# Graph neural network forward pass over edges with segmented scans

A Trainium2 kernel in raw Bass, and a series of changes to it. Each change is traced through the code, then its result is given.

Seven passes walk 100352 padded edges in 98 batches of 1024, two batches per loop turn, with half `s` of each doubled buffer serving alternate batches. In passes 0 to 5 SP loads indices and keep flags, Pool gathers table rows into `G`, PE transposes them into PSUM, DVE runs a segmented scan into `SC`, PE transposes back, and ACT copies the result to `O` and stores it to DRAM. Passes 2 and 3 also run a two-layer edge encoder shared by PE, ACT and DVE, and pass 6 forms running maxima and sums that restart at each segment. Engines are ordered by counting semaphores, several of them primed by DVE increments so that the first batches find their buffers free. Between passes DVE, PE and ACT turn gathered node rows into the next table, and a long setup phase on shared arena columns precedes pass 0.

## The inputs

The reference program's inputs, by name, type and shape:

~~~text
x: float32 [3125, 64]
src: int32 [100000]
dst: int32 [100000]
edge_attr_3: float32 [100000, 3]
edge_weight: float32 [100000]
L0_gnn_W1p: float32 [128, 64]
L0_gnn_b1p: float32 [128]
L0_gnn_W1n: float32 [128, 64]
L0_gnn_b1n: float32 [128]
L0_gnn_W2p: float32 [64, 128]
L0_gnn_b2p: float32 [64]
L0_gnn_W2n: float32 [64, 128]
L0_gnn_b2n: float32 [64]
L2_gnn_W: float32 [64, 64]
L2_gnn_b: float32 [64]
L3_gnn_Wd1: float32 [3, 64]
L3_gnn_bd1: float32 [64]
L3_gnn_g1: float32 [64]
L3_gnn_b1: float32 [64]
L3_gnn_Wd2: float32 [64, 64]
L3_gnn_bd2: float32 [64]
L3_gnn_g2: float32 [64]
L3_gnn_b2: float32 [64]
L3_gnn_W1: float32 [64, 64]
L3_gnn_W2: float32 [64, 64]
L3_gnn_W3: float32 [64, 64]
~~~

## The kernel

This version passes the check below. Parts that the changes do not touch are left out, as marked.

~~~python
import concourse.bass as bass
from concourse import mybir
from contextlib import ExitStack
N_NODES, D = 3125, 64
NP, NT = 125, 25
N_EDGES = 100000
GROUP, CPG = 512, 4
BATCH = 2 * GROUP
NB = -(-N_EDGES // BATCH)
NB += NB % 2
EP = NB * BATCH
HALF = EP // 2
EC = EP // 128
TURNS = NB // 2
FREE = 2
BIG = 1.0e30
EPS = 1e-5
def gnn_kernel(nc, x, src_seq, src_half, dst_pad, dst_prev, w_seq, w_rows, attr, W1pT, b1p, W1nT, b1n,
               W2pT, b2p, W2nT, b2n, L2WT, L2b, Wd1, bd1, g1, b1, Wd2, bd2, g2, b2, W1, W2, W3, out):
    f32, i32, u8 = mybir.dt.float32, mybir.dt.int32, mybir.dt.uint8
    ALU, ACT, AX = mybir.AluOpType, mybir.ActivationFunctionType, mybir.AxisListType
    with ExitStack() as ctx:
        def sb(name, shape, dt=f32):
            return ctx.enter_context(nc.sbuf_tensor(name, shape, dt))
        def sem(name):
            return ctx.enter_context(nc.semaphore(name))
        def dram(name, shape, dt=f32):
            return nc.dram_tensor(name, shape, dt, kind="Internal").ap()
# ... lines 29 to 36 left out
        STARTS = dram("w1_at_starts", (EP + N_NODES, D))
        KEEP = dram("keep_flags", (EP,), u8)
        DENC = dram("encoded_attr", (128, HALF))
        WC = dram("centred_wd1", (3, D))
# ... lines 41 to 74 left out
        LWT = sb("LWT", [D, D])
# ... lines 76 to 89 left out
        zrow = sb("zrow", [1, 192])
        midn = sb("midn", [128, 1], i32)
        midn_f = sb("midn_f", [128, 1])
        midl = sb("midl", [128, 1], i32)
        keep = sb("keep", [128, 2, BATCH], u8)
        wq = sb("wq", [128, EC, 2])
        idx = sb("idx", [128, 2, 8], i32)
        ARENA = 15400
        arena = sb("arena", [128, ARENA])
        top = [0]
        def carve(cols):
            a = arena[:, top[0]:top[0] + cols]
            top[0] += cols
            return a
        def retyped(a, dt):
            return a.bitcast(dt)
        cur_i = retyped(carve(EC), i32)
        prev_i = retyped(carve(EC), i32)
        wr = carve(EC)
        keepf = carve(EC)
        keep8 = retyped(carve(EC // 4), u8)
        wpn = carve(3 * EC).rearrange("p (q e) -> p q e", q=3)
        sc = carve(3 * EC).rearrange("p (q e) -> p q e", q=3)
        qrows = carve(4 * EC).rearrange("p (e q) -> p e q", q=4)
        blast = carve(EC)
        junk = carve(EC)
        brow = carve(EC)
        brow_i = retyped(carve(EC)[0:1, :], i32)
        setup_top = top[0]
        blkrows = retyped(arena[:, 4 * EC + EC // 4:4 * EC + EC // 4 + NT * 128], i32).rearrange("p (t e) -> p t e", t=NT)
        q4n = sb("q4n", [128, NT, 4])
        T3 = sb("T3", [128, 3])
        K3 = sb("K3", [128, 3])
        kmin = sb("kmin", [128, 1])
        krow = sb("krow", [3, 128])
        crow = sb("crow", [3, 129])
        carry = sb("carry", [128, 3])
        top[0] = 0
        G = carve(2 * 8 * 128).rearrange("p (h k w) -> p h k w", h=2, k=8)
        O = carve(2 * 8 * 192)
        SC = carve(2 * BATCH).rearrange("p (h e) -> p h e", h=2)
# ... lines 131 to 146 left out
        PS = ctx.enter_context(nc.psum_tensor("PS", [128, 8, 512], f32))
        def banks(a, n):
            return PS[:, a:a + n, :].rearrange("p b e -> p (b e)")
        loaded = sem("loaded")
        consts = sem("consts")
        inited = sem("inited")
        keep_w = sem("keep_w")
        tails = sem("tails")
        tails_t = sem("tails_t")
        q_ready = sem("q_ready")
        q_w = sem("q_w")
        blk_ready = sem("blk_ready")
        blk_rows = sem("blk_rows")
# ... lines 160 to 164 left out
        deg_sd = sem("deg_sd")
        dwprep = sem("dwprep")
        dwdma = sem("dwdma")
        dwpe = sem("dwpe")
# ... lines 169 to 189 left out
        gathered = [[sem(f"gathered{p}_{i}") for i in range(2)] for p in range(7)]
        weighted = sem("weighted")
        transposed = sem("transposed")
        scanned = sem("scanned")
        back = sem("back")
        evac = sem("evac")
        out_done = [sem(f"out_done{i}") for i in range(2)]
        attr_in = sem("attr_in")
        y_done = sem("y_done")
        yc_ready = sem("yc_ready")
        sq_ready = sem("sq_ready")
        v_ready = sem("v_ready")
        sd_ready = sem("sd_ready")
        rs_ready = sem("rs_ready")
        yn_ready = sem("yn_ready")
        gelu_ready = sem("gelu_ready")
        d_w = sem("d_w")
        l3_in = [sem(f"l3_in{i}") for i in range(2)]
        nbig_ready = sem("nbig_ready")
        hold_ready = sem("hold_ready")
        l_ready = sem("l_ready")
        m_ready = sem("m_ready")
        mcol_ready = sem("mcol_ready")
        dm0_ready = sem("dm0_ready")
# ... lines 214 to 218 left out
        def ready(b):
            return b + 1 + FREE
        def freed(b):
            return b + 1
        WIDTH = [128, 128, D, D, D, D, 128]
        TABLE = [T128, T128, T64, T64, T64, T64, T128]
        STATES = [S128, S128, S64, S64, S64, S64, S192]
        N_LOADS = 31
        def seq_rows(S, w):
            return S[0:EP, :].rearrange("(i u p c) w -> i p u (c w)", u=2, p=128, c=CPG)
        half_rows = S192[0:EP, :].rearrange("(u i p c) w -> i p u (c w)", u=2, p=128, c=CPG)
        starts_rows = STARTS[0:EP, :].rearrange("(u i p c) w -> u i p c w", u=2, p=128, c=CPG)
        def rows_of(p):
            w = 192 if p == 6 else WIDTH[p]
            return rows[0:NP, 0:NT * w].rearrange("p (t w) -> p t w", t=NT)
        def flat(a):
            return a[0:NP].rearrange("p t d -> p (t d)")
        def bc(a, n):
            return a.unsqueeze(2).to_broadcast([a.shape[0], a.shape[1], n])
        groups = [(4 * g, min(4, NT - 4 * g)) for g in range(-(-NT // 4))]
        NG = len(groups)
        block = ctx.enter_context(nc.Block())
        @block.sync
        def _(sp):
            def load(dst, src):
                sp.dma_start(dst, src).then_inc(loaded, 16)
# ... lines 245 to 250 left out
            load(junk, w_seq)
            sp.wait_ge(inited, 1)
            load(Wcat[0:64, :], W1pT)
            load(Wcat[64:128, :], W1nT)
# ... lines 255 to 280 left out
            sp.dma_start(S64[EP:EP + 1, :], zrow[:, 0:64]).then_inc(out_done[1], 16)
            sp.wait_ge(inited, 2)
            sp.wait_ge(out_done[0], 16)
            sp.wait_ge(out_done[1], 16)
            zf = STARTS[0:EP, :].rearrange("(p r) w -> p (r w)", p=128)
            zc = EC * D // 16
            for k in range(16):
                sp.dma_start(zf[:, k * zc:(k + 1) * zc], rows[:, 0:zc]).then_inc(zeroed, 16)
            sp.wait_ge(keep_w, 1)
            sp.dma_start(KEEP.rearrange("(p e) -> p e", p=128), keep8).then_inc(keep_w, 16)
            sp.wait_ge(q_ready, 1)
            sp.dma_start(Q4.rearrange("(p e) q -> p (e q)", p=128), qrows.rearrange("p e q -> p (e q)")).then_inc(q_w, 16)
            sp.wait_ge(dwprep, 1)
            sp.dma_start(WC, Wd1r[:]).then_inc(dwdma, 16)
            sp.wait_ge(dwdma, 96)
            sp.dma_start(Wd1b[0:3, 0:64], WC).then_inc(dwdma, 16)
            sp.dma_start(Wd1b[3:6, 64:128], WC).then_inc(dwdma, 16)
            for p in range(7):
                w = WIDTH[p]
                sp.wait_ge(tab_ready, p + 1)
                sp.dma_start(TABLE[p].rearrange("(p t) w -> p t w", p=NP), tab[0:NP, :, 0:w]).then_inc(tab_w, 16)
                if p == 6:
                    sp.dma_start(T128A.rearrange("(p t) w -> p t w", p=NP), rows_of(0)).then_inc(tab_w, 16)
                    sp.dma_start(W1T.rearrange("(p t) w -> p t w", p=NP), acc[0:NP]).then_inc(tab_w, 16)
                    sp.wait_ge(starts_w, 16 * NT)
                table = src_half if p == 6 else src_seq
                b0 = NB * p
                with sp.Fori(0, TURNS) as n:
                    for s in range(2):
                        b = n * 2 + s
                        sp.wait_ge(transposed, freed(b0 + b))
                        sp.nop(nofuse=True)
                        sp.dma_start(idx[:, s, :], table[bass.ds(b, 1)].rearrange("o p k -> (o p) k")).then_inc(idx_in[s], 16)
                        if p < 6:
                            sp.wait_ge(scanned, freed(b0 + b))
                            sp.nop(nofuse=True)
                            sp.dma_start(keep[:, s, :], KEEP[bass.ds(b * BATCH, BATCH)].partition_broadcast(128)
                                         ).then_inc(keep_in[s], 16)
                        else:
                            sp.wait_ge(m_ready, freed(b))
                            sp.nop(nofuse=True)
                            for u in range(2):
                                sp.dma_start(keep[64 * u:64 * u + 64, s, 0:GROUP],
                                             KEEP[bass.ds(b * GROUP + u * HALF, GROUP)].partition_broadcast(64)
                                             ).then_inc(keep_in[s], 16)
                            for u in range(2):
                                sp.dma_start(Dw[:, s, :, u, :],
                                             starts_rows[u][bass.ds(b, 1)].rearrange("o p c w -> (o p) c w")
                                             ).then_inc(l3_in[s], 16)
                            sp.dma_start(dT[:, s, :], DENC[:, bass.ds(b * GROUP, GROUP)]).then_inc(l3_in[s], 16)
                        if p in (2, 3) and s == 0:
                            j = n + (p - 2) * TURNS
                            sp.wait_ge(y_done, j * 2 + 1)
                            sp.nop(nofuse=True)
                            for u in range(2):
                                sp.dma_start(attr_t[3 * u:3 * u + 3, :],
                                             attr[u][:, bass.ds(j * GROUP, GROUP)]).then_inc(attr_in, 16)
            for s in range(2):
                sp.wait_ge(out_done[s], 16 * (7 * TURNS + 1))
            sp.dma_start(arow[0:NP, :], S192[HALF - 1].partition_broadcast(NP)).then_inc(arow_r, 16)
            sp.wait_ge(fin_ready, 1)
            sp.dma_start(out.rearrange("(p t) d -> p t d", p=NP), xs[0:NP]).then_inc(fin_w, 16)
            sp.wait_ge(fin_w, 16)
        @block.gpsimd
        def _(pool):
            nc.gpsimd.memset(ident[:], 0.0).then_inc(consts, 1)
            nc.gpsimd.iota(nid_i[:], pattern=[[1, NT]], base=0, channel_multiplier=NT).then_inc(consts, 1)
            pool.wait_ge(consts, 2)
            nc.gpsimd.affine_select(out=ident[:], in_=ident[:], compare_op=ALU.not_equal, fill=1.0, base=0,
                                    pattern=[[-1, 128]], channel_multiplier=1).then_inc(consts, 1)
            pool.wait_ge(blk_ready, 1)
            blocks = dst_pad.rearrange("(j k) -> j k", k=128)
            for t in range(NT):
                nc.gpsimd.indirect_dma_start(blkrows[0:NP, t, :], None, blocks,
                                             bass.IndirectOffsetOnAxis(blk_i[0:NP, t:t + 1], 0)).then_inc(blk_rows, 16)
            pool.wait_ge(last_ready, 1)
            pool.wait_ge(q_w, 16)
            for t in range(NT):
                nc.gpsimd.indirect_dma_start(q4n[0:NP, t, :], None, Q4,
                                             bass.IndirectOffsetOnAxis(last_i[0:NP, t:t + 1], 0)).then_inc(q_rows, 16)
            for p in range(7):
                w = WIDTH[p]
                pool.wait_ge(tab_w, 16 * (p + 1) + (32 if p == 6 else 0))
                if p == 6:
                    pool.wait_ge(zeroed, 16 * 16)
                    for t in range(NT):
                        nc.gpsimd.indirect_dma_start(STARTS, bass.IndirectOffsetOnAxis(start_i[0:NP, t:t + 1], 0),
                                                     acc[0:NP, t, :], None).then_inc(starts_w, 16)
                    nc.gpsimd.indirect_dma_start(midw[:, 64:128], None, W1T,
                                                 bass.IndirectOffsetOnAxis(midn[:], 0)).then_inc(mid_r, 16)
                pool.nop(nofuse=True)
                with pool.Fori(0, TURNS) as n:
                    for s in range(2):
                        pool.wait_ge(idx_in[s], n * 16 + 16 * (TURNS * p + 1))
                        pool.nop(nofuse=True)
                        for k in range(8):
                            to = (k % CPG) * 2 + k // CPG if p == 6 else k
                            table = T128A if p == 6 and k < CPG else TABLE[p]
                            nc.gpsimd.indirect_dma_start(G[:, s, to, 0:w], None, table,
                                                         bass.IndirectOffsetOnAxis(idx[:, s, k:k + 1], 0)
                                                         ).then_inc(gathered[p][s], 16)
                for s in range(2):
                    pool.wait_ge(out_done[s], 16 * (TURNS * (p + 1) + 1))
                if p == 0:
                    pool.wait_ge(zeroed, 16 * 16)
                if p == 6:
                    pool.wait_ge(zrow_w, 16)
                dst_rows = rows_of(p)
                for t in range(NT):
# ... lines 390 to 393 left out
        def _(pe):
            pe.wait_ge(tails, 1)
            nc.tensor.matmul(PS[:, 0, :], ones_row[:], brow[0:1, 0:512], start=True, stop=True)
            nc.tensor.matmul(PS[:, 1, 0:EC - 512], ones_row[:], brow[0:1, 512:EC], start=True, stop=True).then_inc(tails_t, 1)
            pe.wait_ge(consts, 3)
            pe.wait_ge(tails, 2)
# ... lines 400 to 402 left out
            nc.tensor.transpose(PS[:, 3, 0:3], crow[:, 0:128], ident[0:3, 0:3]).then_inc(tails_t, 1)
            pe.wait_ge(dwprep, 2)
            nc.tensor.matmul(PS[:, 4, 0:2], Cm[:], bdc[:], start=True, stop=True).then_inc(dwpe, 1)
            def forward(p, b, s, gather_count):
                w = WIDTH[p]
                pe.wait_ge(gathered[p][s], gather_count)
                if p < 2:
                    pe.wait_ge(weighted, b + 1)
                pe.wait_ge(scanned, freed(b))
                pe.nop(nofuse=True)
                T = PS[:, 2 * s:2 * s + 2, :]
                for k in range(8):
                    u, c = k // CPG, k % CPG
                    last = nc.tensor.transpose(T[0:w, u, :].rearrange("p (q c) -> p q c", c=CPG)[:, :, c],
                                               G[:, s, k, 0:w], ident[:])
                last.then_inc(transposed, 1)
            def backward(p, b, s):
                w = WIDTH[p]
                pe.wait_ge(scanned, ready(b))
                pe.wait_ge(evac, freed(b))
                pe.nop(nofuse=True)
                for k in range(8):
                    u, c = k // CPG, k % CPG
                    o = banks(4 + 2 * s, 2)[:, k * w:(k + 1) * w]
                    i = SC[0:w, s, u * GROUP:(u + 1) * GROUP].rearrange("p (q c) -> p q c", c=CPG)[:, :, c]
                    last = nc.tensor.transpose(o, i, ident[0:w, 0:w])
                last.then_inc(back, 1)
            def encode_y(j, layer):
                e = j * 2 + layer
                if layer == 0:
                    pe.wait_ge(attr_in, j * 32 + 32)
                    w_, r_ = Wd1b[:], attr_t[:]
                else:
                    pe.wait_ge(gelu_ready, e)
                    w_, r_ = Wd2b[:], d1[:]
                pe.wait_ge(yc_ready, e + 1)
                nc.tensor.matmul(PS[:, 5, :], w_, r_, start=True, stop=True).then_inc(y_done, 1)
            def encode_var(j, layer):
                pe.wait_ge(sq_ready, j * 2 + (layer + 1))
                nc.tensor.matmul(PS[:, 7, :], Vm[:], sqd[:], start=True, stop=True).then_inc(v_ready, 1)
            def project(k, zw, src, rhs):
                pe.wait_ge(z_ready, k + 1)
                def turn(g):
                    t0, m = groups[g]
                    G0 = NG * k + g
                    for t in range(m):
                        last = nc.tensor.transpose(PS[0:zw, G0 % 2, t * NP:(t + 1) * NP], src[0:NP, t0 + t, 0:zw],
                                                   ident[0:NP, 0:NP])
                    last.then_inc(z_tr, 1)
                turn(0)
                for g, (t0, m) in enumerate(groups):
# ... lines 454 to 458 left out
                    if k == 0:
                        if g >= 2:
                            pe.wait_ge(h1_sb, g - 1)
                        nc.tensor.matmul(PS[:, 2 + g % 2, 0:m * NP], Wcat[:], zT[:, G0 % 2, 0:m * NP],
                                         start=True, stop=True).then_inc(h1_mm, 1)
                        pe.wait_ge(h1_sb, g + 1)
                        lhs = h1T[:, G0 % 2, :]
# ... lines 466 to 468 left out
                    for t in range(m):
                        bank, col = (4 + 2 * (G0 % 2) + t // 2, (t % 2) * ow)
                        last = nc.tensor.matmul(PS[0:NP, bank, col:col + ow], lhs[0:rhs.shape[0], t * NP:(t + 1) * NP],
                                                rhs, start=True, stop=True)
                    last.then_inc(mm_done, 1)
            for p in range(6):
                b0 = NB * p
                if p == 0:
                    pe.wait_ge(inited, 3)
                with pe.Fori(0, TURNS) as n:
                    j = n + (p - 2) * TURNS if p in (2, 3) else None
# ... lines 480 to 493 left out
            pe.wait_ge(mid_r, 16)
            nc.tensor.matmul(PS[:, 7, 0:1], midw, ident[:, 0:1], start=True, stop=True).then_inc(mid_t, 1)
            def forward6(b, i, s, turn):
                pe.wait_ge(l3_in[s], turn * 48 + 48)
# ... lines 498 to 510 left out
                for u, part in ((0, slice(0, 64)), (1, slice(192, 256))):
                    for c in range(CPG):
                        cols = PS[64 * u:64 * u + 64, 2 + s, :].rearrange("p (q c) -> p q c", c=CPG)[:, :, c]
                        last = nc.tensor.matmul(cols, Gs[:, c, part], ident[:], start=False, stop=(c == CPG - 1),
                                                skip_group_check=True)
                last.then_inc(transposed, 1)
            def backward6(b, s):
                pe.wait_ge(sums_ready, b + 1 - b0)
                pe.wait_ge(evac, ready(b - 1))
                for q, t in enumerate((mx[:, s, 1:GROUP + 1], ss[:, s, :], nn[:, s, :])):
                    for c in range(CPG):
                        last = nc.tensor.transpose(PS[:, 4 + q, c * 128:(c + 1) * 128],
                                                   t.rearrange("p (q c) -> p q c", c=CPG)[:, :, c], ident[:])
                last.then_inc(back, 1)
            forward6(b0, 0, 0, 0)
            with pe.Fori(0, TURNS - 1) as n:
# ... lines 527 to 529 left out
                backward6(n * 2 + (b0 + 1), 1)
            forward6(b0 + NB - 1, NB - 1, 1, TURNS - 1)
            backward6(b0 + NB - 2, 0)
            backward6(b0 + NB - 1, 1)
        @block.scalar
        def _(act):
            def std(k, src, dst, got, done, bias):
                act.wait_ge(got, k)
                nc.scalar.activation(dst, src, ACT.Sqrt, bias=bias, scale=1.0).then_inc(done, 1)
            std(1, q4n[0:NP, :, 0:3], sdegs[0:NP], deg_ready, deg_sd, 0.0)
            std(1, var[0:NP], sd[0:NP], ln_var, ln_sd, eps[0:NP])
            def store(p, b, s, turn):
                w = WIDTH[p]
                act.wait_ge(back, ready(b))
                act.wait_ge(out_done[s], turn * 16 + 16 * (TURNS * p + 1))
                o = O[:, s * 1536:s * 1536 + 8 * w]
                nc.scalar.copy(o, banks(4 + 2 * s, 2)[:, 0:8 * w]).then_inc(evac, 1)
                act.wait_ge(evac, ready(b))
                dst = seq_rows(STATES[p], w)[bass.ds(turn * 2 + s, 1)].rearrange("o p u e -> (o p) u e")
                act.dma_start(dst, o.rearrange("p (u e) -> p u e", u=2)).then_inc(out_done[s], 16)
            def encode(j, layer):
                e = j * 2 + layer
                act.wait_ge(v_ready, e + 1)
                nc.scalar.activation(sdd, PS[:, 7, :], ACT.Sqrt, bias=eps[:], scale=1.0).then_inc(sd_ready, 1)
                act.wait_ge(yn_ready, e + 2)
                if layer == 1:
                    act.wait_ge(d_w, j * 16 + 16)
                nc.scalar.activation((d1, d2)[layer], yn, ACT.Gelu, bias=bcol[:, layer:layer + 1],
                                     scale=gcol[:, layer:layer + 1]).then_inc(gelu_ready, 1)
                if layer == 1:
                    act.wait_ge(gelu_ready, e + 1)
                    act.dma_start(DENC[:, bass.ds(j * GROUP, GROUP)], d2).then_inc(d_w, 16)
            def take(k, zw):
                for g, (t0, m) in enumerate(groups):
                    G0 = NG * k + g
                    act.wait_ge(z_tr, G0 + 1)
                    if G0 >= 2:
                        act.wait_ge(mm_done, G0 - 1)
                    nc.scalar.copy(zT[0:zw, G0 % 2, 0:m * NP], PS[0:zw, G0 % 2, 0:m * NP]).then_inc(z_sb, 1)
                    if k == 0:
                        act.wait_ge(h1_mm, g + 1)
                        nc.scalar.activation(h1T[:, G0 % 2, 0:m * NP], PS[:, 2 + g % 2, 0:m * NP], ACT.Relu,
                                             bias=bias1[:], scale=1.0).then_inc(h1_sb, 1)
            act.wait_ge(inited, 2)
            act.dma_start(S192[EP:EP + 1, :], zrow[:, :]).then_inc(zrow_w, 16)
            act.wait_ge(inited, 3)
            act.dma_start(DENC[0:1, 0:192], zrow[:, :]).then_inc(d_w, 16)
            for p in range(6):
                b0 = NB * p
                if p == 2:
                    act.wait_ge(dwprep, 3)
                    act.wait_ge(dwdma, 128)
                    act.wait_ge(d_w, 16)
                with act.Fori(0, TURNS) as n:
                    j = n + (p - 2) * TURNS if p in (2, 3) else None
                    for s in range(2):
                        if j is not None:
                            act.wait_ge(yc_ready, j * 2 + (s + 2))
                            nc.scalar.activation(sqd, yc, ACT.Square).then_inc(sq_ready, 1)
                        store(p, n * 2 + (b0 + s), s, n)
                        if j is not None:
                            encode(j, s)
                if p == 0:
                    take(0, 128)
                if p == 1:
                    std(2, var[0:NP], sd[0:NP], ln_var, ln_sd, eps[0:NP])
                if p == 4:
                    std(3, var[0:NP], sd[0:NP], ln_var, ln_sd, eps[0:NP])
                if p == 5:
                    take(1, D)
                    std(4, var[0:NP], sd[0:NP], ln_var, ln_sd, eps[0:NP])
                    take(2, D)
            b0 = NB * 6
            def reset_term(turn, s):
                act.wait_ge(keep_in[s], turn * 32 + (16 * TURNS * 6 + 32))
                nc.scalar.activation(nbig[:, s, :], keep[:, s, 0:GROUP], ACT.Identity,
                                     bias=bigcol[:], scale=BIG).then_inc(nbig_ready, 1)
            def exps(i):
                act.wait_ge(dm_ready, i + 1)
                nc.scalar.activation(rr, dm, ACT.Exp).then_inc(exp_ready, 1)
                act.wait_ge(lm_ready, i + 1)
                nc.scalar.activation(ee, lm, ACT.Exp).then_inc(exp_ready, 1)
            def store6(b, i, s, turn):
                act.wait_ge(back, ready(b))
                act.wait_ge(out_done[s], turn * 16 + 16 * (TURNS * 6 + 1))
                o = O[:, s * 1536:(s + 1) * 1536].rearrange("p (u c q w) -> p q c u w", u=2, c=CPG, q=3)
                for q in range(3):
                    last = nc.scalar.copy(o[:, q], PS[:, 4 + q, :].rearrange("p (c u w) -> p c u w", c=CPG, u=2))
                last.then_inc(evac, 1)
                act.wait_ge(evac, ready(b))
                act.dma_start(half_rows[bass.ds(i, 1)].rearrange("o p u e -> (o p) u e"),
                              O[:, s * 1536:(s + 1) * 1536].rearrange("p (u e) -> p u e", u=2)).then_inc(out_done[s], 16)
# ... lines 622 to 637 left out
            for s in range(2):
                act.wait_ge(out_done[s], 16 * (TURNS * 7 + 1))
            act.wait_ge(d_w, 16 * (NB + 1))
        @block.vector
        def _(dve):
            v = nc.vector
            steps = [0]
            def link(ins):
                steps[0] += 1
                ins.then_inc(chain, 1)
                dve.wait_ge(chain, steps[0])
            TT, TS, STT = v.tensor_tensor, v.tensor_scalar, v.scalar_tensor_tensor
            v.memset(Wd2b[:], 0.0)
            v.memset(zrow[:], 0.0)
            v.memset(rows[:], 0.0).then_inc(inited, 1)
            link(v.memset(Wd1b[:], 0.0))
            v.memset(ones_row[:], 1.0)
# ... lines 655 to 662 left out
            dve.wait_ge(out_done[1], 16)
            v.memset(zrow[:, 64:128], 1.0).then_inc(inited, 1)
            dve.wait_ge(loaded, 16 * N_LOADS)
            link(TT(keepf, cur_i, prev_i, ALU.is_equal))
# ... lines 667 to 687 left out
            for q in range(3):
                v.tensor_tensor_scan(qrows[:, :, q], keepf, wpn[:, q, :], carry[:, q:q + 1], ALU.mult, ALU.add)
            v.tensor_copy(qrows[:, :, 3], cur_i).then_inc(q_ready, 1)
            link(v.tensor_copy(blast, banks(0, 2)[:, 0:EC]))
            for t in range(NT):
# ... lines 693 to 727 left out
            link(TS(nt_a[0:NP], endn[0:NP], float(HALF), None, ALU.is_gt))
            link(TT(gates[0:NP], gates[0:NP], nt_a[0:NP], ALU.mult))
            TS(Wcat[64:128, :], Wcat[64:128, :], -1.0, None, ALU.mult)
            TS(nident[:], ident[:], -1.0, None, ALU.mult)
            TT(bias1[:], bias1[:], bias1n[:], ALU.subtract)
            link(TT(b2d[:], b2bc[:, 0, :], b2bc[:, 1, :], ALU.subtract))
            link(v.tensor_reduce(wm[0:3], Wd1r[:], AX.X, ALU.add))
            link(TS(wm[0:3], wm[0:3], 1.0 / D, None, ALU.mult))
            TS(Wd1r[:], Wd1r[:], wm[0:3], None, ALU.subtract).then_inc(dwprep, 1)
            dve.wait_ge(dwprep, 1)
            for u in range(2):
                q = slice(64 * u, 64 * u + 64)
                link(v.tensor_reduce(wm[q], Wd2b[q, q], AX.X, ALU.add))
                link(TS(wm[q], wm[q], 1.0 / D, None, ALU.mult))
                link(TS(Wd2b[q, q], Wd2b[q, q], wm[q], None, ALU.subtract))
            TT(Cm[:], ident[:], Vm[:], ALU.subtract).then_inc(dwprep, 1)
            dve.wait_ge(dwpe, 1)
            v.tensor_copy(bdcc[:], PS[:, 4, 0:2]).then_inc(dwprep, 1)
            def layernorm(k):
                X, Hn, Sq = xs[0:NP], h[0:NP], sq[0:NP]
                link(v.tensor_reduce(mean[0:NP], X, AX.X, ALU.add))
                link(TS(mean[0:NP], mean[0:NP], 1.0 / D, None, ALU.mult))
                link(TT(Hn, X, bc(mean[0:NP], D), ALU.subtract))
                link(TT(Sq, Hn, Hn, ALU.mult))
                link(v.tensor_reduce(var[0:NP], Sq, AX.X, ALU.add))
                TS(var[0:NP], var[0:NP], 1.0 / D, None, ALU.mult).then_inc(ln_var, 1)
                dve.wait_ge(ln_sd, k)
                link(v.reciprocal(sd[0:NP], sd[0:NP]))
                link(TT(Hn, Hn, bc(sd[0:NP], D), ALU.mult))
                link(TS(Hn, Hn, 0.0, None, ALU.max))
            def wide(a):
                return a.rearrange("p t (q d) -> p t q d", q=2)
            layernorm(1)
            link(TT(tab[0:NP, :, 0:64], h[0:NP], bc(dinv2[0:NP, :, 0], D), ALU.mult))
            TT(tab[0:NP, :, 64:128], h[0:NP], bc(dinv2[0:NP, :, 1], D), ALU.mult).then_inc(tab_ready, 1)
            v.engine_nop().then_inc(scanned, FREE)
            v.engine_nop().then_inc(back, FREE)
            v.engine_nop().then_inc(evac, FREE)
            v.engine_nop().then_inc(transposed, FREE)
            v.engine_nop().then_inc(m_ready, FREE)
            v.engine_nop().then_inc(yc_ready, 1)
            v.engine_nop().then_inc(yn_ready, 1)
            v.engine_nop().then_inc(y_done, FREE)
            v.engine_nop().then_inc(inited, 1)
            def edge_pass(p):
                w = WIDTH[p]
                b0 = NB * p
                link(v.memset(SC[:, 1, BATCH - 1:BATCH], 0.0))
                with dve.Fori(0, TURNS) as n:
                    for s in range(2):
                        b = n * 2 + (b0 + s)
                        if p < 2:
                            dve.wait_ge(gathered[p][s], n * 128 + 128)
                            g = G[:, s].rearrange("p k (q d) -> p (k q) d", q=2)
                            ww = wq[:, bass.ds(n * 16 + 8 * s, 8), :].rearrange("p k q -> p (k q)")
                            TT(g, g, bc(ww, D), ALU.mult).then_inc(weighted, 1)
                        dve.wait_ge(keep_in[s], n * 16 + 16 * (TURNS * p + 1))
                        dve.wait_ge(transposed, ready(b))
                        dve.wait_ge(back, freed(b))
                        dve.wait_ge(scanned, ready(b - 1))
                        v.tensor_tensor_scan(SC[0:w, s, :], keep[0:w, s, :],
                                             banks(2 * s, 2)[0:w, :], SC[0:w, 1 - s, BATCH - 1:BATCH],
                                             ALU.mult, ALU.max if p == 5 else ALU.add).then_inc(scanned, 1)
                        if p in (2, 3):
                            j = n + (p - 2) * TURNS
                            e = j * 2 + s
                            dve.wait_ge(y_done, ready(e))
                            dve.wait_ge(yn_ready, e + 1)
                            TS(yc, PS[:, 5, :], bdcc[:, s:s + 1], None, ALU.add).then_inc(yc_ready, 1)
                            dve.wait_ge(yc_ready, e + 2)
                            dve.wait_ge(sd_ready, e + 1)
                            v.reciprocal(rsd, sdd).then_inc(rs_ready, 1)
                            dve.wait_ge(rs_ready, e + 1)
                            TT(yn, yc, rsd, ALU.mult).then_inc(yn_ready, 1)
            def node_rows_in(p):
                dve.wait_ge(node_rows, 16 * NT * (p + 1))
            edge_pass(0)
            node_rows_in(0)
            R = rows_of(0)
# ... lines 807 to 816 left out
            dve.wait_ge(mm_read, NG)
            v.engine_nop().then_inc(tab_ready, 1)
            edge_pass(1)
            node_rows_in(1)
            R = rows_of(1)
# ... lines 822 to 830 left out
            for p in (2, 3, 4):
                edge_pass(p)
                node_rows_in(p)
                R = rows_of(p)
# ... lines 835 to 853 left out
            layernorm(4)
            v.engine_nop().then_inc(z_ready, 1)
            for g, (t0, m) in enumerate(groups):
                G0 = 2 * NG + g
# ... lines 858 to 869 left out
            link(v.memset(nn[:, 1, GROUP - 1:GROUP], 0.0))
            v.engine_nop().then_inc(l_ready, 1)
            v.engine_nop().then_inc(ev_ready, FREE)
            v.engine_nop().then_inc(tab_ready, 1)
            dve.wait_ge(mid_t, 1)
            link(v.tensor_copy(hold[:, GROUP - 1:GROUP], PS[:, 7, 0:1]))
            b0 = NB * 6
            with dve.Fori(0, TURNS) as n:
                for s in range(2):
# ... lines 879 to 885 left out
                    TT(lg, PS[:, 1, :], hold, ALU.add).then_inc(l_ready, 1)
                    dve.wait_ge(back, freed(i + b0))
                    v.tensor_copy(mx[:, s, 0:1], mx[:, 1 - s, GROUP:GROUP + 1]).then_inc(mcol_ready, 1)
                    dve.wait_ge(l_ready, i + 2)
                    dve.wait_ge(mcol_ready, i + 1)
                    dve.wait_ge(nbig_ready, i + 1)
                    v.tensor_tensor_scan(mx[:, s, 1:GROUP + 1], nbig[:, s, :], lg, mx[:, s, 0:1],
                                         ALU.add, ALU.max).then_inc(m_ready, 1)
                    dve.wait_ge(m_ready, ready(i))
                    TT(dm, mx[:, s, 0:GROUP], mx[:, s, 1:GROUP + 1], ALU.subtract).then_inc(dm0_ready, 1)
                    dve.wait_ge(dm0_ready, i + 1)
# ... lines 897 to 906 left out
            R = rows_of(6)
            mB, sB, nB = R[:, :, 0:64], R[:, :, 64:128], R[:, :, 128:192]
            A = arow[0:NP].unsqueeze(1).to_broadcast([NP, NT, 192])
            H, C, Q = h[0:NP], acc[0:NP], sq[0:NP]
# ... lines 911 to 926 left out
_W = [('W1pT', 'L0_gnn_W1p', True), ('b1p', 'L0_gnn_b1p', False), ('W1nT', 'L0_gnn_W1n', True),
# ... lines 928 to 933 left out
def kernel(**inputs):
# ... lines 935 to 937 left out
    def padded(a, fill):
        return np.concatenate([a, np.full((EP - N_EDGES,) + a.shape[1:], fill, a.dtype)])
# ... lines 940 to 943 left out
    def in_batches(a):
        return a.reshape(NB, 2, 128, CPG).transpose(0, 2, 1, 3).reshape(NB, 128, 8)
    def in_half_batches(a):
        return a.reshape(2, NB, 128, CPG).transpose(1, 2, 0, 3).reshape(NB, 128, 8)
# ... lines 948 to 962 left out
    args = [nc.dram_tensor(f"in_{k}", a.shape, mybir.dt.from_np(a.dtype), kind="ExternalInput").ap()
            for k, a in arrays.items()]
    args.append(nc.dram_tensor("out_x", (N_NODES, D), mybir.dt.float32, kind="ExternalOutput").ap())
# ... lines 966 to 969 left out
~~~

## The check

Each version is built for the chip and then run in the instruction-level simulator with its race detector on. The run must end, and the outputs must be finite and agree with the reference within bounds. A version can fail by a data race (a PSUM bank conflict among them), a semaphore race, a deadlock, NaN or inf, wrong values, a read of memory that it has not written, or a refusal by the build. The simulator fills memory that was never written with NaN and refuses most reads of bytes that still belong to an earlier tile.

## Change 1, to the kernel above

~~~diff
--- before.py
+++ after.py
@@ -116,7 +116,7 @@
         brow = carve(EC)
         brow_i = retyped(carve(EC)[0:1, :], i32)
         setup_top = top[0]
-        blkrows = retyped(arena[:, 4 * EC + EC // 4:4 * EC + EC // 4 + NT * 128], i32).rearrange("p (t e) -> p t e", t=NT)
+        blkrows = retyped(rows[:, 0:NT * 128], i32).rearrange("p (t e) -> p t e", t=NT)
         q4n = sb("q4n", [128, NT, 4])
         T3 = sb("T3", [128, 3])
         K3 = sb("K3", [128, 3])
@@ -196,6 +196,7 @@
         out_done = [sem(f"out_done{i}") for i in range(2)]
         attr_in = sem("attr_in")
         y_done = sem("y_done")
+        y_read = sem("y_read")
         yc_ready = sem("yc_ready")
         sq_ready = sem("sq_ready")
         v_ready = sem("v_ready")
@@ -288,13 +289,13 @@
                 sp.dma_start(zf[:, k * zc:(k + 1) * zc], rows[:, 0:zc]).then_inc(zeroed, 16)
             sp.wait_ge(keep_w, 1)
             sp.dma_start(KEEP.rearrange("(p e) -> p e", p=128), keep8).then_inc(keep_w, 16)
-            sp.wait_ge(q_ready, 1)
-            sp.dma_start(Q4.rearrange("(p e) q -> p (e q)", p=128), qrows.rearrange("p e q -> p (e q)")).then_inc(q_w, 16)
             sp.wait_ge(dwprep, 1)
             sp.dma_start(WC, Wd1r[:]).then_inc(dwdma, 16)
             sp.wait_ge(dwdma, 96)
             sp.dma_start(Wd1b[0:3, 0:64], WC).then_inc(dwdma, 16)
             sp.dma_start(Wd1b[3:6, 64:128], WC).then_inc(dwdma, 16)
+            sp.wait_ge(q_ready, 1)
+            sp.dma_start(Q4.rearrange("(p e) q -> p (e q)", p=128), qrows.rearrange("p e q -> p (e q)")).then_inc(q_w, 16)
             for p in range(7):
                 w = WIDTH[p]
                 sp.wait_ge(tab_ready, p + 1)
@@ -309,16 +310,13 @@
                     for s in range(2):
                         b = n * 2 + s
                         sp.wait_ge(transposed, freed(b0 + b))
-                        sp.nop(nofuse=True)
                         sp.dma_start(idx[:, s, :], table[bass.ds(b, 1)].rearrange("o p k -> (o p) k")).then_inc(idx_in[s], 16)
                         if p < 6:
                             sp.wait_ge(scanned, freed(b0 + b))
-                            sp.nop(nofuse=True)
                             sp.dma_start(keep[:, s, :], KEEP[bass.ds(b * BATCH, BATCH)].partition_broadcast(128)
                                          ).then_inc(keep_in[s], 16)
                         else:
                             sp.wait_ge(m_ready, freed(b))
-                            sp.nop(nofuse=True)
                             for u in range(2):
                                 sp.dma_start(keep[64 * u:64 * u + 64, s, 0:GROUP],
                                              KEEP[bass.ds(b * GROUP + u * HALF, GROUP)].partition_broadcast(64)
@@ -331,7 +329,6 @@
                         if p in (2, 3) and s == 0:
                             j = n + (p - 2) * TURNS
                             sp.wait_ge(y_done, j * 2 + 1)
-                            sp.nop(nofuse=True)
                             for u in range(2):
                                 sp.dma_start(attr_t[3 * u:3 * u + 3, :],
                                              attr[u][:, bass.ds(j * GROUP, GROUP)]).then_inc(attr_in, 16)
@@ -409,7 +406,6 @@
                 if p < 2:
                     pe.wait_ge(weighted, b + 1)
                 pe.wait_ge(scanned, freed(b))
-                pe.nop(nofuse=True)
                 T = PS[:, 2 * s:2 * s + 2, :]
                 for k in range(8):
                     u, c = k // CPG, k % CPG
@@ -420,7 +416,6 @@
                 w = WIDTH[p]
                 pe.wait_ge(scanned, ready(b))
                 pe.wait_ge(evac, freed(b))
-                pe.nop(nofuse=True)
                 for k in range(8):
                     u, c = k // CPG, k % CPG
                     o = banks(4 + 2 * s, 2)[:, k * w:(k + 1) * w]
@@ -435,7 +430,7 @@
                 else:
                     pe.wait_ge(gelu_ready, e)
                     w_, r_ = Wd2b[:], d1[:]
-                pe.wait_ge(yc_ready, e + 1)
+                pe.wait_ge(y_read, e + 1)
                 nc.tensor.matmul(PS[:, 5, :], w_, r_, start=True, stop=True).then_inc(y_done, 1)
             def encode_var(j, layer):
                 pe.wait_ge(sq_ready, j * 2 + (layer + 1))
@@ -551,7 +546,7 @@
                 e = j * 2 + layer
                 act.wait_ge(v_ready, e + 1)
                 nc.scalar.activation(sdd, PS[:, 7, :], ACT.Sqrt, bias=eps[:], scale=1.0).then_inc(sd_ready, 1)
-                act.wait_ge(yn_ready, e + 2)
+                act.wait_ge(yn_ready, e + 1)
                 if layer == 1:
                     act.wait_ge(d_w, j * 16 + 16)
                 nc.scalar.activation((d1, d2)[layer], yn, ACT.Gelu, bias=bcol[:, layer:layer + 1],
@@ -584,7 +579,7 @@
                     j = n + (p - 2) * TURNS if p in (2, 3) else None
                     for s in range(2):
                         if j is not None:
-                            act.wait_ge(yc_ready, j * 2 + (s + 2))
+                            act.wait_ge(yc_ready, j * 2 + (s + 1))
                             nc.scalar.activation(sqd, yc, ACT.Square).then_inc(sq_ready, 1)
                         store(p, n * 2 + (b0 + s), s, n)
                         if j is not None:
~~~

The change places blkrows over rows, issues the Q4 write after the Wd1b copies, drops several SP and PE nops, makes encode_y wait on a new semaphore y_read, and lowers ACT's yn_ready and yc_ready thresholds by one. Two things are to be checked: whether the zeroed DMAs have finished reading rows before blkrows is gathered into it, and whether y_read reaches e + 1 for every encode_y.

Sixteen SP DMAs, `sp.dma_start(zf[:, k * zc:(k + 1) * zc], rows[:, 0:zc]).then_inc(zeroed, 16)`, read columns 0 to 3135 of `rows` and report on `zeroed`, 256 in all. `blkrows` is now `rows[:, 0:NT * 128]`, so Pool's 25 gathers write columns 0 to 3199 on 125 partitions. In front of them Pool waits for `consts` and `blk_ready`, which no printed line ties to `zeroed`; its first `pool.wait_ge(zeroed, 16 * 16)` stands behind the loop of pass 0. The Trainium skill's DMA page leaves only a waited completion semaphore to order two DMAs. A gather can therefore overwrite zeros that SP's DMAs are still reading, and `STARTS` receives node numbers: a data race on `rows`.

`y_read` enters with two lines, its creation and `pe.wait_ge(y_read, e + 1)`. It stays at 0, while `encode_y(0, 0)` needs 1, so pass 2 would stop. ACT's lowered thresholds, which now count the priming increment as a step, also act only in passes 2 and 3. The gathers belong to setup and precede even `pool.wait_ge(q_w, 16)`, so the race on `rows` is met first.

Verdict: it fails with a data race.

Result: the version failed with a data race.

~~~text
RaceCondition: Single-core race (core 0)
WRITE(rows) without proper synchronization with prior op READ(rows) that updates zeroed to 256, but this WRITE only waited on zeroed >= 0. Both are SDMA packets (numbered per (queue, engine) ring, over the whole run, in the order their producers registered them): prior is packets on HWDGE queue of SP (qSPDynamicHW) engines 0,1,2,3,4,5,6,7,8,9,10,11,12,13,14,15 (#53 on engine 0); current is packets on SWDGE queue 0 (qPoolDynamic) engines 0,1,2,3,4 (#0 on engine 0): different DMA queues, and nothing but a waited semaphore orders packets across queues. Remedy: wait the earlier DMA's semaphore bef [cut]
[cut]
~~~

## Change 2, to the kernel above

~~~diff
--- before.py
+++ after.py
@@ -409,7 +409,6 @@
                 if p < 2:
                     pe.wait_ge(weighted, b + 1)
                 pe.wait_ge(scanned, freed(b))
-                pe.nop(nofuse=True)
                 T = PS[:, 2 * s:2 * s + 2, :]
                 for k in range(8):
                     u, c = k // CPG, k % CPG
@@ -420,7 +419,6 @@
                 w = WIDTH[p]
                 pe.wait_ge(scanned, ready(b))
                 pe.wait_ge(evac, freed(b))
-                pe.nop(nofuse=True)
                 for k in range(8):
                     u, c = k // CPG, k % CPG
                     o = banks(4 + 2 * s, 2)[:, k * w:(k + 1) * w]
~~~

The change removes the nop that stood between the semaphore waits and the first of the eight transposes in both forward and backward on PE. Two things are to be checked: whether the waits on gathered, weighted and scanned in forward all hold before PS is overwritten and G is read, and whether the waits on scanned and evac in backward both hold before its first transpose.

In `forward`, `weighted` reaches b + 1 when DVE's TT has scaled batch b, and that TT itself waited for `gathered` at n * 128 + 128, eight gathers of 16. `scanned` starts at 2, so `freed(b)` = b + 1 means scan b - 2 has ended, within a pass the last reader of banks 2s and 2s + 1. These waits, that on `weighted` only for p < 2, stand on PE's own stream ahead of the eight transposes. The removed nop carried no wait and no increment. The Trainium skill's page on debugging hangs shows a wait both as its own instruction and carried by an engine instruction; either way the first transpose is held. Its TensorE page says MATMULs start in program order, and a float32 matmul loads its own weights, so the other seven start behind it.

In `backward`, `ready(b)` = b + 3 means scan b has written `SC[:, s]`. `evac` starts at 2, so b + 1 means ACT has copied batch b - 2 out of bank 4 + 2s and, where w is 128, bank 5 + 2s. Both waits remain directly before the loop, so the first transpose reads finished scan results and writes free banks.

Verdict: it passes the check.

Result: the version passed the check.

## Change 3, to the kernel above

~~~diff
--- before.py
+++ after.py
@@ -313,12 +313,10 @@
                         sp.dma_start(idx[:, s, :], table[bass.ds(b, 1)].rearrange("o p k -> (o p) k")).then_inc(idx_in[s], 16)
                         if p < 6:
                             sp.wait_ge(scanned, freed(b0 + b))
-                            sp.nop(nofuse=True)
                             sp.dma_start(keep[:, s, :], KEEP[bass.ds(b * BATCH, BATCH)].partition_broadcast(128)
                                          ).then_inc(keep_in[s], 16)
                         else:
                             sp.wait_ge(m_ready, freed(b))
-                            sp.nop(nofuse=True)
                             for u in range(2):
                                 sp.dma_start(keep[64 * u:64 * u + 64, s, 0:GROUP],
                                              KEEP[bass.ds(b * GROUP + u * HALF, GROUP)].partition_broadcast(64)
@@ -331,7 +329,6 @@
                         if p in (2, 3) and s == 0:
                             j = n + (p - 2) * TURNS
                             sp.wait_ge(y_done, j * 2 + 1)
-                            sp.nop(nofuse=True)
                             for u in range(2):
                                 sp.dma_start(attr_t[3 * u:3 * u + 3, :],
                                              attr[u][:, bass.ds(j * GROUP, GROUP)]).then_inc(attr_in, 16)
~~~

The change removes the SP nops that followed the waits on scanned, m_ready and y_done, and leaves the one after the wait on transposed. Two things are to be checked: whether the waits on scanned and m_ready still hold back every DMA that refills keep, Dw and dT, and whether the wait on y_done still holds back both DMAs into attr_t.

For p < 6, `sp.wait_ge(scanned, freed(b0 + b))` asks for b0 + b + 1. `scanned` starts at 2, so scan b0 + b - 2, the last reader of `keep[:, s]`, has ended. For p = 6, `m_ready` also starts at 2 and b + 1 means the DVE scan of batch b - 2 has ended; that scan waited for `nbig_ready`, which ACT raises after reading `keep`. Behind this wait SP issues two DMAs into `keep`, two into `Dw` and one into `dT`, in the same order. The Trainium skill's DMA page says a wait is served on the issuing sequencer before dispatch. The nops held no wait or increment, so all five DMAs stay behind `m_ready`, and the `keep` load of the other passes behind `scanned`.

`y_done` starts at 2 and gains one per `encode_y`. At j * 2 + 1 it counts 2j - 1 matmuls, up to step 2j - 2, which is layer 0 of turn j - 1 and the previous reader of `attr_t`. The loop `for u in range(2)` follows the wait, so both DMAs are issued only after that read.

Verdict: it passes the check.

Result: the version passed the check.

## Change 4, to the kernel above

~~~diff
--- before.py
+++ after.py
@@ -551,7 +551,7 @@
                 e = j * 2 + layer
                 act.wait_ge(v_ready, e + 1)
                 nc.scalar.activation(sdd, PS[:, 7, :], ACT.Sqrt, bias=eps[:], scale=1.0).then_inc(sd_ready, 1)
-                act.wait_ge(yn_ready, e + 2)
+                act.wait_ge(yn_ready, e + 1)
                 if layer == 1:
                     act.wait_ge(d_w, j * 16 + 16)
                 nc.scalar.activation((d1, d2)[layer], yn, ACT.Gelu, bias=bcol[:, layer:layer + 1],
@@ -734,7 +734,6 @@
             link(v.tensor_reduce(wm[0:3], Wd1r[:], AX.X, ALU.add))
             link(TS(wm[0:3], wm[0:3], 1.0 / D, None, ALU.mult))
             TS(Wd1r[:], Wd1r[:], wm[0:3], None, ALU.subtract).then_inc(dwprep, 1)
-            dve.wait_ge(dwprep, 1)
             for u in range(2):
                 q = slice(64 * u, 64 * u + 64)
                 link(v.tensor_reduce(wm[q], Wd2b[q, q], AX.X, ALU.add))
@@ -760,15 +759,14 @@
             layernorm(1)
             link(TT(tab[0:NP, :, 0:64], h[0:NP], bc(dinv2[0:NP, :, 0], D), ALU.mult))
             TT(tab[0:NP, :, 64:128], h[0:NP], bc(dinv2[0:NP, :, 1], D), ALU.mult).then_inc(tab_ready, 1)
-            v.engine_nop().then_inc(scanned, FREE)
-            v.engine_nop().then_inc(back, FREE)
-            v.engine_nop().then_inc(evac, FREE)
-            v.engine_nop().then_inc(transposed, FREE)
-            v.engine_nop().then_inc(m_ready, FREE)
-            v.engine_nop().then_inc(yc_ready, 1)
-            v.engine_nop().then_inc(yn_ready, 1)
-            v.engine_nop().then_inc(y_done, FREE)
-            v.engine_nop().then_inc(inited, 1)
+            v.memset(SC[:, 0, 0:1], 0.0).then_inc(scanned, FREE)
+            v.memset(SC[:, 0, 0:1], 0.0).then_inc(back, FREE)
+            v.memset(SC[:, 0, 0:1], 0.0).then_inc(evac, FREE)
+            v.memset(SC[:, 0, 0:1], 0.0).then_inc(transposed, FREE)
+            v.memset(SC[:, 0, 0:1], 0.0).then_inc(m_ready, FREE)
+            v.memset(SC[:, 0, 0:1], 0.0).then_inc(yc_ready, 1)
+            v.memset(SC[:, 0, 0:1], 0.0).then_inc(y_done, FREE)
+            v.memset(SC[:, 0, 0:1], 0.0).then_inc(inited, 1)
             def edge_pass(p):
                 w = WIDTH[p]
                 b0 = NB * p
@@ -792,7 +790,6 @@
                             j = n + (p - 2) * TURNS
                             e = j * 2 + s
                             dve.wait_ge(y_done, ready(e))
-                            dve.wait_ge(yn_ready, e + 1)
                             TS(yc, PS[:, 5, :], bdcc[:, s:s + 1], None, ALU.add).then_inc(yc_ready, 1)
                             dve.wait_ge(yc_ready, e + 2)
                             dve.wait_ge(sd_ready, e + 1)
~~~

The change drops DVE's wait on dwprep, replaces the priming engine_nops with memsets of SC[:, 0, 0:1], and removes yn_ready's priming and DVE's wait on it, lowering ACT's threshold by one. Two things are to be checked: whether each TS overwrites yc only after the previous TT has read it, and whether wm is rewritten only after the Wd1r subtraction has read it.

`TS(yc, PS[:, 5, :], ...)` for step e now waits on `y_done` alone. At e = 2 that is `encode_y(1, 0)`, which takes `attr_in` and `yc_ready` at 3: the priming increment and the TS of steps 0 and 1. The TT of step 1, which reads `yc`, counts on `yn_ready`; it reaches PE through `gelu_ready`, which the layer 0 branch does not take. So this overwrite is unordered, but it lies in pass 2.

In setup, `TS(Wd1r[:], Wd1r[:], wm[0:3], None, ALU.subtract)` reads `wm` on partitions 0 to 2 and raises `dwprep`, outside `link`. The next DVE instruction is `link(v.tensor_reduce(wm[q], Wd2b[q, q], AX.X, ALU.add))` with q = 0 to 63, which writes those partitions. The last wait before it is the `chain` wait of the 1.0 / D scaling, one instruction too early to cover the subtraction. The write of `wm` is unordered against the read, and setup meets it before pass 2. The check's ordering rule is what breaks.

Verdict: it fails with a data race.

Result: the version failed with a data race.

~~~text
RaceCondition: Single-core race (core 0)
WRITE(wm) without proper synchronization with prior op READ(wm) which is DVE instruction #98, but this WRITE is only synchronized with DVE instructions through #97.
Prior Instruction I-3183 : DVE TensorScalarPtr wait:S[chain]>=73 out=[dt.float32@Wd1r_set:[[64, 3], [1, 64]]] in=[dt.float32@Wd1r_set:[[64, 3], [1, 64]], dt.float32@wm_set:[[1, 3], [1, 1]]] op0=AluOpType.subtract reverse0=False op1=AluOpType.bypass reverse1=False apply_transpose=False is_tensor_scalar_addr=False is_scalar_tensor_tensor=False is_tensor_tensor_scan=False negate_second_output=False  update:S[dwprep]++1
Current Instruction I-3184 : DVE TensorReduce out=[dt.float32@wm_set:[[1, 64], [1, 1]]] in=[dt.float32@Wd2b_set:[[128, 64], [1, 64]]] op=AluOpType.add axis=AxisListType.X  update:S[chain]++1
  Fil
~~~

## Change 5, to the kernel above

~~~diff
--- before.py
+++ after.py
@@ -372,6 +372,8 @@
                 with pool.Fori(0, TURNS) as n:
                     for s in range(2):
                         pool.wait_ge(idx_in[s], n * 16 + 16 * (TURNS * p + 1))
+                        pool.nop(nofuse=True)
+                        pool.wait_ge(transposed, n * 2 + freed(NB * p + s))
                         pool.nop(nofuse=True)
                         for k in range(8):
                             to = (k % CPG) * 2 + k // CPG if p == 6 else k
~~~

The change makes Pool, before each batch's eight gathers into G, wait on transposed as well as idx_in, with a further nop between the two waits. Two things are to be checked: whether transposed can reach n * 2 + freed(NB * p + s) in all seven passes without the gathers it holds back, and whether that count means G[:, s] has been read by its previous transposes.

SP loads `idx[:, s, :]` for batch b = 2n + s of pass p only after `sp.wait_ge(transposed, freed(b0 + b))`, which is 98p + 2n + s + 1. The load adds 16 to `idx_in[s]`, and Pool's first wait asks for n * 16 + 16 * (49p + 1), the count with that load included. Pool's new wait, `n * 2 + freed(NB * p + s)`, is the same 98p + 2n + s + 1. Once `idx_in` holds, `transposed` has already passed that number, in all seven passes, so the second wait adds no dependency. The extra nop neither waits nor increments.

`transposed` is primed with `FREE` = 2 and gains one from the last of a batch's eight transposes in `forward`, or from the last matmul of `forward6`. With B = 98p + 2n + s, a count of B + 1 is the priming plus B - 1 batches, up to B - 2, the previous user of half s. The Trainium skill's TensorE page says MATMULs complete in program order, so that last one implies every earlier PE read of `G[:, s]` for its batch. For B = 0 and 1 the priming alone meets the wait.

Verdict: it passes the check.

Result: the version passed the check.
